# A change to a kernel

A Trainium2 kernel in raw Bass. Each change is traced through the code before it is run; then its result is given, and at the end why.

## The inputs

From the reference program:

~~~python
kernel_name = 'mk_prb_d2_jaxref_r4_7cb4f4'
~~~

The reference program's inputs, by name, type and shape:

~~~text
L0_attn_input_sequence: float32 [2, 2048, 256]
L0_attn_steps_raw: float32 [64]
L0_attn_G_raw: float32 [64]
L0_attn_A_raw: float32 [64]
L0_attn_B_mat: float32 [64, 256, 2]
L0_attn_C_mat: float32 [256, 64, 2]
L0_attn_D_vec: float32 [256]
L0_ffn_weights: float32 [256, 256]
L0_ffn_scale: float32 [256]
L0_ffn_bias: float32 [256]
L1_attn_W_qkv: float32 [256, 768]
L1_attn_b_qkv: float32 [768]
L1_attn_W_out: float32 [256, 256]
L1_attn_b_out: float32 [256]
L1_ffn_ln1_w: float32 [256]
L1_ffn_ln2_w: float32 [256]
L1_ffn_wqkv: float32 [384, 256]
L1_ffn_wo: float32 [256, 256]
L1_ffn_gate_w: float32 [8, 256]
L1_ffn_w13: float32 [8, 1024, 256]
L1_ffn_w2: float32 [8, 256, 512]
~~~

## The kernel

This version passes the check below. Parts that the changes do not touch are left out, as marked.

~~~python
# ... lines 1 to 3 stand in the diff
ALU = mybir.AluOpType
ACT = mybir.ActivationFunctionType
AX = mybir.AxisListType
F32 = mybir.dt.float32
F32R = mybir.dt.float32r
BF16 = mybir.dt.bfloat16
ds = bass.ds
P = 128
B, L, D = 2, 2048, 256
TOK = B * L
KD = D // P
TPB = 4
BT = TPB * P
NBLK = TOK // BT
NBB = NBLK // B
# ... lines 19 to 25 left out
HEADS, HD = 16, 16
GH = 4
NG = HEADS // GH
NGB = B * NG
# ... lines 30 to 40 left out
NE, FFN = 8, 512
# ... lines 42 to 45 left out
        self.eng, self.sem, self.start, self.n = eng, sem, 0, 0
# ... lines 47 to 57 left out
def front(nc, A, M):
    with ExitStack() as ctx:
        def sb(name, shape, dt=F32):
            return ctx.enter_context(nc.sbuf_tensor(name, shape, dt))
        def sem(name):
            return nc.alloc_semaphore(name)
        NXN = 3
        OWN = 3
        x_in = sb("f_x", [P, NBLK, TPB, D])
        xn = [sb(f"f_xn{s}", [P, TPB, D]) for s in range(NXN)]
# ... lines 68 to 71 left out
        rs = sb("f_rs", [P, NBLK, TPB])
# ... lines 73 to 78 left out
        aug_r = sb("f_augr", [P, NAUG], F32R)
# ... lines 80 to 82 left out
        part = [sb(f"f_part{i}", [P, BT]) for i in range(2)]
        tr = [[M["ps"][2 * i + k] for k in range(KD)] for i in range(2)]
        bu = [M["ps"][4 + i] for i in range(2)]
        ident, xnT, f2, pw, r1, r2 = M["ident"], M["xnT"], M["f2"], M["pw"], M["r1"], M["r2"]
        s_const, s_params = sem("front_consts_loaded"), sem("front_params_loaded")
        s_x = M["s_moved"]
        s_var, s_sd, s_rs = sem("front_var_ready"), sem("front_sd_ready"), sem("front_inverse_ready")
        s_xn, s_xd, s_tr = sem("front_xn_ready"), sem("front_xn_first_ready"), sem("front_transposed")
        s_xnT, s_bu, s_f = sem("front_xnT_ready"), sem("front_bu_ready"), sem("front_bu_scaled")
        s_dve, s_exp, s_arg, s_tanh, s_cf = (sem("front_dve"), sem("front_exp"), sem("front_tanh_arg"),
                                             sem("front_tanh"), sem("front_coefs"))
        s_step, s_pool, s_pw = sem("front_matrix_ready"), sem("front_pool"), sem("front_powers_ready")
        s_aug, s_augr, s_augst = sem("front_aug_loaded"), sem("front_aug_rounded"), sem("front_aug_stored")
        x_d = A["x"].rearrange("b (n p) d -> p (b n) d", p=P)
        block = ctx.enter_context(nc.Block())
        def vector_load(eng, dst, src, done):
            with nc.allow_non_contiguous_dma(reason="a vector, one feature per partition"):
                eng.dma_start(dst, src).then_inc(done, 16)
        @block.sync
        def _(sp):
# ... lines 103 to 109 left out
            for dst, src in ((M["wa"][:, :, :], A["w_qkv"].rearrange("(k p) m -> p k m", p=P)),
# ... lines 111 to 113 left out
                sp.dma_start(dst, src).then_inc(M["s_mid_weights"], 16)
            sp.dma_start(aug[:, :], A["c_aug"]).then_inc(s_aug, 16)
            sp.wait_ge(s_augr, 1)
            sp.dma_start(M["aug_d"].rearrange("r h t -> (r h t)").rearrange("(p n) -> p n", p=P),
                         aug_r[:, :].bitcast(F32)).then_inc(s_augst, 16)
            sp.wait_ge(s_augst, 16)
        @block.gpsimd
        def _(pool):
            g = nc.gpsimd
            ch = Chain(pool, s_pool)
            pool.dma_start(ident[:, :], A["c_ident"]).then_inc(s_const, 16)
# ... lines 125 to 166 left out
        C = {n: cf[:, i:i + 1] for i, n in enumerate(
            ("e", "e1", "step", "G", "A", "sg", "S", "iS", "s2", "al", "z", "th", "c1", "c2"))}
        @block.scalar
        def _(act):
# ... lines 171 to 186 left out
            def take(n):
                b, at = n // NBB, n % NBB * BT
                for k in range(KD):
                    act.wait_ge(s_tr, n * KD + k + 1)
                    nc.scalar.activation(xnT[:, b, k, at:at + BT], tr[n % 2][k][:, :], ACT.Copy).then_inc(s_xnT, 1)
                act.wait_ge(s_bu, n + 1)
                nc.scalar.activation(f2[:, n * BT:(n + 1) * BT], bu[n % 2][:, :], ACT.Copy,
                                     scale=C["c2"]).then_inc(s_f, 1)
            act.wait_ge(s_arg, 1)
            nc.scalar.activation(C["th"], C["z"], ACT.Tanh, scale=1.0 / 1.99).then_inc(s_tanh, 1)
            deviation(0)
            deviation(1)
            act.wait_ge(s_cf, 1)
# ... lines 200 to 231 left out
        def _(dve):
# ... lines 233 to 258 left out
            ch.did(v.tensor_scalar(C["A"], par[:, 2:3], 0.0, None, ALU.max))
# ... lines 260 to 265 left out
            ch.did(v.tensor_scalar(C["S"], C["sg"], 1.0, None, ALU.add))
# ... lines 267 to 273 left out
            ch.did(v.tensor_copy(pw[:, 0, 2:3], C["iS"]))
            ch.settle()
            dve.sem_inc(s_cf, 1)
            inverse(0)
            statistics(1)
            dve.wait_ge(s_tanh, 1)
            ch.did(v.tensor_scalar(pw[:, 0, 3:4], C["th"], -1.99, 1.0, ALU.mult, ALU.add))
            ch.did(v.tensor_scalar(pw[:, 0, 1:2], C["th"], -1.99, None, ALU.mult))
            ch.settle()
            dve.sem_inc(s_step, 1)
# ... lines 284 to 339 left out
    for name, shape in (("c_mat", [P, D]), ("w_raw", [P, KD, D]), ("wa", [P, KD, 3 * D]), ("ba", [P, 4]),
                        ("bv", [P, D]), ("wb", [P, KD, 2 * D + 3 * KV * HD]), ("cos", [P, L]), ("sin", [P, L]),
                        ("cols", [P, KD, 4])):
        M[name] = ctx.enter_context(nc.sbuf_tensor("m_" + name, shape, F32))
# ... lines 344 to 347 left out
    at = HALF * j + n * HD
# ... lines 349 to 353 left out
        at = HALF * j + n * HD
# ... lines 355 to 357 left out
    at = HALF * j + DOTS
# ... lines 359 to 361 left out
    at, heads = HALF * j + DOTS, slice(j * PAIRS, (j + 1) * PAIRS)
# ... lines 363 to 365 left out
        def sb(name, shape, dt=F32):
            return ctx.enter_context(nc.sbuf_tensor(name, shape, dt))
        def sem(name):
            return nc.alloc_semaphore(name)
        ps, ident, xnT, y = M["ps"], M["ident"], M["xnT"], M["f2"]
        x_in = [sb(f"m_x{s}", [P, TPB, D]) for s in range(2)]
        x1 = [sb(f"m_x1{s}", [P, TPB, D]) for s in range(2)]
# ... lines 373 to 385 left out
        rs = sb("m_rs", [P, 2, TPB])
# ... lines 387 to 395 left out
        part = [sb(f"m_part{m}", [P, 2, BT], F32R) for m in range(NS)]
        s_w = M["s_mid_weights"]
        s_y, s_term = sem("mid_y_ready"), sem("mid_carried")
        s_x = [sem(f"mid_x_loaded{s}") for s in range(2)]
# ... lines 400 to 406 left out
        s_hi, s_xf, s_lo = sem("mid_high_part"), sem("mid_rope_ready"), sem("mid_low_part")
        s_va = sem("mid_v_ready")
        s_st = [sem(f"mid_rows_stored{s}") for s in range(2)]
        s_pst, s_vst = M["s_moved"][:NS], M["s_moved"][NS]
        s_ms, s_rsd = sem("mid_mean_square"), sem("mid_rms_ready")
        s_dve, s_act, s_zero = sem("mid_dve"), sem("mid_act"), sem("mid_zeroed")
        x_d = A["x"].rearrange("b (n p) d -> p (b n) d", p=P)
        x1_d = M["x1_d"].rearrange("(n p) d -> p n d", p=P)
        xn_d = M["xn_d"].rearrange("(n p) d -> p n d", p=P)
# ... lines 416 to 619 left out
                def high(m):
                    n = P if m < 6 else KV * HD
                    if m < 4:
                        act.wait_ge(s_pr, blk * 13 + (m + 1))
                    else:
                        act.wait_ge(s_xf, blk * 3 + (m - 3))
                    act.wait_ge(s_pst[m], blk * 16 + 16)
                    if m < 4:
                        sc.activation(part[m][:, 0, :], ps[BANK[m]][:, :], ACT.Identity,
                                      bias=ba[:, m:m + 1]).then_inc(s_hi, 1)
                    else:
                        sc.activation(part[m][0:n, 0, :], xf[(blk % 2 * NS + m) % 2][0:n, :], ACT.Copy).then_inc(s_hi, 1)
# ... lines 632 to 765 left out
STEPS = 2 * NGB
QB = 512
NQB = L // QB
# ... lines 769 to 771 left out
NPB = 16
# ... lines 773 to 805 left out
    last = [(what, k) for what, k in work if k < whole[what]]
    return first, work, last
def slot_table(work):
    at, held = {}, []
# ... lines 810 to 817 left out
def attention(nc, A, M):
    FILL = 2
    with ExitStack() as ctx:
        def sb(name, shape, dt=F32):
            return ctx.enter_context(nc.sbuf_tensor(name, shape, dt))
        def sem(name):
            return nc.alloc_semaphore(name)
        ps, ident = M["ps"], M["ident"]
# ... lines 826 to 837 left out
        zeros = sb("a_zeros", [P, FILL, DR])
        numbers = sb("a_numbers", [P, TOK // P])
# ... lines 840 to 844 left out
        s_mt = sem("att_max_pair_scored")
        s_md = sem("att_max_tile_reduced")
        s_top = sem("att_row_maxima")
        s_hi = sem("att_max_high_part")
        s_mp = sem("att_max_parts_ready")
        s_rt = sem("att_max_rows_turned")
        s_re = sem("att_max_rows_copied")
        s_mr = [sem(f"att_max_rows_stored{i}") for i in range(NQB)]
        s_sc = sem("att_pair_scored")
# ... lines 854 to 858 left out
        s_os = [sem(f"att_rows_stored{i}") for i in range(2)]
        s_dve = sem("att_dve")
        BEFORE, WORK, LAST = orders()
        HELD = slot_table(WORK)[1]
        HELD += [("pad", 0)] * (-len(HELD) % RING)
        NSC = 2 * NSP
        EX0, PV0, OE0, TT0, TE0, RT0, RE0, MP0, TOP0, MD0 = 16, NPB // GH, 1, 2, NQB, 1, NQB, 1, NQB, 512
        NL = 2 * (2 * NPROD + 2) * 16
        NMR = 2 * 16
        FILLS = 8
# ... lines 869 to 922 left out
        def _(sp):
# ... lines 924 to 946 left out
            def step(t):
                tb = t - NGB if t >= NGB else t
                b, g = tb // NG, tb % NG
                ao = M["ao_d"][t // NGB].rearrange("(k p) c -> p k c", p=P)
                for what, n in work_of(t):
                    if what == "rows":
                        rows(t, n)
                    elif what == "turn":
                        sp.wait_ge(s_te, t * NQB + (n + 1 + TE0))
# ... lines 956 to 961 stand in the diff
        @block.gpsimd
        def _(pool):
            s_z = sem("att_zeroed")
            pool.sem_inc(s_mp, MP0)
            nc.gpsimd.memset(zeros[:, :, :], 0.0).then_inc(s_z, 1)
            pool.dma_start(numbers[:, :], A["c_ids"]).then_inc(s_zs, 16)
            pool.wait_ge(s_z, 1)
            pool.wait_ge(s_zs, 16)
            nc.gpsimd.tensor_copy(zeros[:, :, D], numbers[:, 0:1].to_broadcast([P, FILL])).then_inc(s_z, 1)
            pool.wait_ge(s_z, 2)
            hs = M["hs_d"].rearrange("(n p) d -> p n d", p=P)
            def empty_rows(i):
                pool.dma_start(hs[:, i * FILL:(i + 1) * FILL, :], zeros[:, :, :]).then_inc(s_zs, 16)
            def parts(t, n):
                high, low = (mpart[:, :, c, :].rearrange("p j (h k) -> p j h k", h=PAIRS) for c in range(2))
                top = row_top[:, :, :].rearrange("p (j h) k -> p j h k", j=2)
                pool.wait_ge(s_top, t * NQB + (n + 1 + TOP0))
                pool.wait_ge(s_rt, t * NQB + (n + RT0))
                nothing = zeros[:, 0, 0:4 * GH].rearrange("p (j h k) -> p j h k", j=2, h=PAIRS)
                nc.gpsimd.tensor_tensor(high, top, nothing, ALU.add).then_inc(s_hi, 1)
                pool.wait_ge(s_hi, t * NQB + (n + 1))
                nc.gpsimd.tensor_tensor(low, top, high.bitcast(F32), ALU.subtract).then_inc(s_mp, 1)
            for n in range(AHEAD):
                parts(0, n)
            for i in range(STEPS * FILLS, HSROWS // P // FILL):
                empty_rows(i)
            def step(t):
                for what, n in work_of(t):
                    if what == "rows":
                        parts(t, n)
                    elif what == "score" and (n - SLEAD) % LOAD_EVERY == 1 and (
                            n - SLEAD) // LOAD_EVERY < len(LOADS) and t + 2 < STEPS:
                        pool.wait_ge(s_pv, t * NGR + PV0)
                        pool.wait_ge(s_sc, t * NSP + n)
                        load(pool, t + 2, LOADS[(n - SLEAD) // LOAD_EVERY])
                    elif what == "score" and (n - SLEAD) % FILL_EVERY == 4:
                        empty_rows(t * FILLS + (n - SLEAD) // FILL_EVERY)
# ... lines 999 to 1158 left out
            def step(t):
                work = work_of(t)
                slot_of = slot_table(work)[0]
                for what, n in work:
                    if what == "score":
                        exponentials(t, n, slot_of[what, n])
                    elif what == "rows":
                        rows(t, n, slot_of[what, n] % RING)
                    elif what == "value":
                        qb, kt, _ = SCORES[n * PAIRS]
                        if kt == 4 * qb + 3:
                            act.wait_ge(s_tt, t * NQB + (qb - 2 + 1 + TT0))
                            act.wait_ge(s_pv, t * NGR + (n + 1 + PV0))
                            nc.scalar.activation(o_sb[qb % 2][:, :], ps_o[:, :], ACT.Copy).then_inc(s_oe, 1)
# ... lines 1173 to 1175 left out
        def _(dve):
# ... lines 1177 to 1200 left out
            def step(t):
                work = work_of(t)
                slot_of = slot_table(work)[0]
                for what, n in work:
                    if what == "max":
                        max_pair(t, n, [(slot_of[what, n] + j) % RING for j in range(2)])
                    elif what == "turn":
                        turned = ps[slot_of[what, n] % RING].rearrange("p (j h c) -> p j h c", j=4, h=GH)
                        dve.wait_ge(s_te, t * NQB + (n + TE0))
                        dve.wait_ge(s_tt, t * NQB + (n + 1 + TT0))
                        ch.did(v.reciprocal(rec[:, :, :], turned[:, :, :, HD]))
                        ch.settle()
                        dve.wait_ge(s_os[n % 2], t * (NQB // 2 * 16) + (n // 2 * 16 + 16))
                        v.tensor_tensor(o_row[n % 2][:, :, :].rearrange("p j (h c) -> p j h c", h=GH),
                                        turned[:, :, :, 0:HD],
                                        rec[:, :, :].unsqueeze(3).to_broadcast([P, 4, GH, HD]), ALU.mult
# ... lines 1217 to 1222 stand in the diff
DR = D + 2
HSROWS = NE * TOK + NE * TR
def after(nc, A, M, out):
    with ExitStack() as ctx:
        def sb(name, shape, dt=F32):
            return ctx.enter_context(nc.sbuf_tensor(name, shape, dt))
# ... lines 1229 to 1249 stand in the diff
        first = sb("p_first", [P, TPB])
# ... lines 1251 to 1255 left out
        odds = sb("p_odds", [P, NBLK, TPB])
        den = sb("p_den", [P, TPB])
# ... lines 1258 to 1263 left out
        ids = sb("p_ids", [P, TOK // P])
# ... lines 1265 to 1267 left out
        need, end, count = (sb(f"p_{n}", [P, NE]) for n in ("need", "end", "count"))
# ... lines 1269 to 1277 stand in the diff
        s_h, s_ht, s_hT = sem("post_h_ready"), sem("post_h_turned"), sem("post_hT_ready")
        s_lt, s_lc, s_lx, s_lg = (sem("post_logits_transposed"), sem("post_logits_copied"),
                                  sem("post_logits_turned"), sem("post_logits_ready"))
        s_hk = sem("post_h_kept")
        s_st = [sem(f"post_residual_stored{s}") for s in range(2)]
        s_gap, s_odds = sem("post_logit_gap"), sem("post_odds")
        s_sel, s_pre, s_take = sem("post_experts_chosen"), sem("post_places_counted"), sem("post_places_read")
        s_place, s_sc, s_cnt = sem("post_places_ready"), sem("post_rows_scattered"), sem("post_totals_ready")
        s_dve = sem("post_dve")
        rows = [M["ao_d"][0], M["ao_d"][1], M["x1_d"], M["xn_d"]]
        rows = [d.rearrange("(n p) d -> p n d", p=P) for d in rows]
        out_v = out.rearrange("(n p) d -> p n d", p=P)
        w13_d = A["w13"].rearrange("e (k p) m -> p e k m", p=P)
# ... lines 1291 to 1293 left out
        def _(sp):
            def load(n):
                s = n % 2
                for tile, d in zip((ao[0][s], ao[1][s], x1[s], xn[s]), rows):
                    sp.dma_start(tile[:, :, :], d[:, n * TPB:(n + 1) * TPB, :]).then_inc(s_in[s], 16)
            def store(n):
                sp.dma_start(out_v[:, n * TPB:(n + 1) * TPB, :], res[n % 2][:, :, :]).then_inc(s_st[n % 2], 16)
            def expert(e):
                if e >= 2:
                    sp.wait_ge(M["s_high"], e - 1)
# ... lines 1304 to 1316 stand in the diff
                             (sums[:, 0, :], "c_sums")):
                sp.dma_start(dst, A[src]).then_inc(s_k, 16)
# ... lines 1319 to 1325 left out
            for n in range(NBLK - 2, NBLK):
                sp.wait_ge(s_xp, n + 1)
                store(n)
            for s in range(2):
                sp.wait_ge(s_st[s], NBLK // 2 * 16)
        @block.gpsimd
        def _(pool):
            g = nc.gpsimd
            g.memset(ones[:, :], 1.0).then_inc(s_one, 1)
            g.memset(lgT[:, :], 0.0).then_inc(s_one, 1)
            def scatter(n):
                pool.wait_ge(s_place, n + 1)
                for c in range(2):
# ... lines 1339 to 1362 stand in the diff
                s = n % 2
# ... lines 1364 to 1369 stand in the diff
                            ins = pe.transpose(ps[2 * a + k][:, j * P:(j + 1) * P],
                                               ao[a][s][:, j, k * P:(k + 1) * P], ident[:, :])
# ... lines 1372 to 1382 left out
            def back(n):
# ... lines 1384 to 1390 stand in the diff
                    ins = pe.matmul(ps[2][0:NE, :], gate[:, k, :], h2T[:, k, :],
# ... lines 1392 to 1405 stand in the diff
                pe.matmul(to.rearrange("p (j e) -> p j e", e=NE), ones[:, :],
                          sums[:, n, :].unsqueeze(1).to_broadcast([P, TPB, NE]), start=False, stop=False)
# ... lines 1408 to 1414 left out
            for n in range(NBLK):
                if n + 1 < NBLK:
                    front(n + 1)
# ... lines 1418 to 1426 stand in the diff
        def _(act):
# ... lines 1428 to 1440 left out
            def back(n):
                for k in range(KD):
                    act.wait_ge(s_ht, n * KD + (k + 1))
                    sc.activation(h2T[:, k, :], ps[k][:, :], ACT.Copy).then_inc(s_hT, 1)
                act.wait_ge(s_lt, n + 1)
                sc.activation(lgT[0:NE, :], ps[2][0:NE, :], ACT.Copy).then_inc(s_lc, 1)
# ... lines 1447 to 1449 left out
            def high(e):
                own = M["w13"][:, e * KD:(e + 1) * KD, :]
                act.wait_ge(M["s_w13"][e % 2], e // 2 * 16 + 16)
                sc.activation(own, own.bitcast(F32), ACT.Copy).then_inc(M["s_high"], 1)
            act.wait_ge(s_one, 1)
            turned(0)
            norm(0)
# ... lines 1457 to 1471 stand in the diff
        def _(dve):
# ... lines 1473 to 1475 left out
            def step(ins):
                ch.did(ins)
                ch.settle()
            def residual(n):
                s = n % 2
                dve.wait_ge(s_in[s], (n // 2 + 1) * 64)
                if n >= 2:
                    dve.wait_ge(s_st[s], n // 2 * 16)
                dve.wait_ge(s_pj, n * 2 + 1)
                for q in range(2):
                    two = slice(2 * q, 2 * q + 2)
                    ch.did(v.tensor_tensor(res[s][:, two, :], ps[4 + q].rearrange("p (j d) -> p j d", j=2),
                                           x1[s][:, two, :], ALU.add))
# ... lines 1489 to 1497 left out
                v.tensor_tensor(res[s][:, :, :], res[s][:, :, :], xp[:, :, :], ALU.add).then_inc(s_xp, 1)
            def norm(n):
                dve.wait_ge(s_sq, n + 1)
# ... lines 1501 to 1510 stand in the diff
                dve.wait_ge(s_lx, n + 1)
                v.tensor_copy(lg[:, :, :], ps[3].rearrange("p (j e) -> p j e", j=TPB)[:, :, 0:NE]).then_inc(s_lg, 1)
                dve.wait_ge(s_lg, n + 1)
# ... lines 1514 to 1530 left out
            def places(n):
# ... lines 1532 to 1536 left out
                dve.wait_ge(s_take, n + 1)
                step(v.tensor_reduce(posf[:, :, :], picked[:, :, :, :], AX.X, ALU.add))
                step(v.tensor_copy(pos[:, n, :, :], posf[:, :, :]))
# ... lines 1540 to 1547 stand in the diff
                step(v.tensor_tensor(count[:, :], ps[0][:, 0:NE], start[:, :], ALU.subtract))
                step(v.tensor_tensor(more[:, :, :], count[:, :].unsqueeze(2).to_broadcast([P, NE, PER]),
# ... lines 1550 to 1564 left out
            norm(0)
# ... lines 1566 to 1574 stand in the diff
            logits(NBLK - 1)
# ... lines 1576 to 1581 stand in the diff
            return ctx.enter_context(nc.sbuf_tensor(name, shape, dt))
        def sem(name):
            return nc.alloc_semaphore(name)
        ps, ident, w13, w2, pos = M["ps"], M["ident"], M["w13"], M["w2"], M["pos"]
# ... lines 1586 to 1592 stand in the diff
        y = [sb(f"e_y{r}", [P, D]) for r in range(R)]
        token = [sb(f"e_token{r}", [P, 1], mybir.dt.uint32) for r in range(R)]
        weight = [sb(f"e_weight{r}", [P, 1]) for r in range(R)]
        last = [sb(f"e_last{c}", [P, DR]) for c in range(2)]
        sum0 = sb("e_sum0", [P, D])
        ps_g, ps_u = ps[0:2], ps[2:4]
        ps_t, ps_h, ps_y = ps[4:7]
# ... lines 1600 to 1608 stand in the diff
        s_st = [sem(f"exp_results_stored{r}") for r in range(R)]
        s_add, s_ok = sem("exp_results_added"), sem("exp_addition_landed")
# ... lines 1611 to 1617 stand in the diff
        def _(sp):
            for r in range(R):
                sp.sem_inc(s_st[r], 16)
# ... lines 1621 to 1623 left out
            def load(n, s):
                sp.wait_ge(s_ht, n + 1)
                sp.wait_ge(s_tag, n + 1)
                sp.dma_start(x_in[s][:, :], hs_d[:, ds(rows_of(n), 1), :].rearrange("p o d -> p (o d)")
                             ).then_inc(s_x[s], 16)
# ... lines 1629 to 1641 left out
            sp.wait_ge(s_add, NTILES * 16)
            sp.dma_start(out[0:P, :], sum0[:, :]).then_inc(s_first, 16)
            sp.wait_ge(s_first, STORED)
# ... lines 1645 to 1656 stand in the diff
                    pool.sem_inc(s_ok, 1)
# ... lines 1658 to 1669 stand in the diff
            pe.sem_inc(s_gt, AHEAD)
            pe.sem_inc(s_dn, AHEAD)
            pe.wait_ge(M["s_high"], NE)
# ... lines 1673 to 1682 left out
            def up(n, s):
                e = expert(n)
                pe.wait_ge(s_hT, n + (1 + AHEAD))
# ... lines 1686 to 1695 stand in the diff
# ... lines 1696 to 1733 left out
# ... lines 1734 to 1742 stand in the diff
                nc.scalar.activation(hT[0][s][:, :, :].rearrange("p k t -> p (k t)"), ps_h[:, 0:D],
                                     ACT.Copy).then_inc(s_hi, 1)
# ... lines 1745 to 1767 left out
        def _(dve):
# ... lines 1769 to 1787 left out
            def result(i, n, r):
                dve.wait_ge(s_dn, n + (1 + AHEAD))
# ... lines 1790 to 1799 stand in the diff
# ... lines 1800 to 1822 left out
def program(nc, A, out):
    with ExitStack() as ctx:
        def dram(name, shape, dt=F32):
            return nc.dram_tensor(name, shape, dt).ap()
        M = {"x1_d": dram("x1_rows", (TOK, D)), "xn_d": dram("xn_rows", (TOK, D)),
             "qa_d": dram("qa_parts", (2, B * D, L), F32), "ka_d": dram("ka_parts", (2, B * D, L), F32),
             "qb_d": dram("qb_parts", (2, B * D, L), F32), "kb_d": dram("kb_parts", (2, B * KV * HD, L), F32),
             "aug_d": dram("aug_rows", (2 * SLOPED + 2, HEADS, L), F32),
             "va_d": dram("va_tiles", (TOK, HEADS * VW)), "vb_d": dram("vb_tiles", (TOK, KV * VW)),
             "hs_d": dram("expert_rows", (HSROWS, DR)),
# ... lines 1833 to 1835 left out
        M["ident"] = ctx.enter_context(nc.sbuf_tensor("ident", [P, P], F32))
        with ExitStack() as early:
            def of_both(name, shape, dt):
                return early.enter_context(nc.sbuf_tensor(name, shape, dt))
# ... lines 1840 to 1845 left out
            with ExitStack() as first:
                def sb(name, shape, dt=F32):
                    return first.enter_context(nc.sbuf_tensor(name, shape, dt))
# ... lines 1849 to 1854 left out
                M["s_moved"] = [nc.alloc_semaphore(f"x_loaded_or_parts_stored{n}") for n in range(NBLK)]
# ... lines 1856 to 1861 stand in the diff
# ... lines 1862 to 1865 left out
        M["w13"] = keep("w13", [P, NE * KD, 2 * FFN], F32R)
# ... lines 1867 to 1872 stand in the diff
    import numpy as np
# ... lines 1874 to 1896 left out
    pos = np.arange(L, dtype=np.float32)[None, :]
# ... lines 1898 to 1901 left out
    at = np.arange(HEADS).reshape(NG, PAIRS, 2).transpose(0, 2, 1).reshape(-1)
# ... lines 1903 to 1927 left out
    feed, A = {}, {}
# ... lines 1929 to 1931 left out
        A[name] = nc.dram_tensor(f"in_{name}", a.shape, _mybir.dt.from_np(a.dtype), kind="ExternalInput").ap()
# ... lines 1933 to 1936 left out
~~~

## The check

Each version is built for the chip and then run in the instruction-level simulator with its race detector on. The run must end, and the outputs must be finite and agree with the reference within bounds. A version can fail by a data race, a semaphore race, a deadlock, NaN or inf, wrong values, a read of memory that it has not written, or a refusal by the build. The simulator fills memory that was never written with NaN and refuses most reads of bytes that still belong to an earlier tile. The race detector takes semaphore waits and drains, with what follows from them, as order. Queue order serves between TensorE's matmuls and transposes, except in the row-tile case below; on another engine it does not order a compute instruction's write after an earlier compute instruction's read, whatever the distance. It also counts as data races, when nothing orders them, two engines on one PSUM bank and 32-partition quadrant, reads included; two matmuls from different row tiles of one tiling mode into one bank and quadrant; and two Pool instructions in which different Q7 cores both read or both write the same 16 partitions, the cores being counted from each operand's start partition. A wait on an engine's compute instruction covers its earlier compute instructions. Most reads of SBUF or PSUM bytes last written under another tensor's name are refused, padding included.

## Change 1, to the kernel above

~~~diff
--- before.py
+++ after.py
@@ -1,3 +1,4 @@
+import math
 from contextlib import ExitStack
 import concourse.bass as bass
 from concourse import mybir
@@ -956,6 +957,10 @@
                         sp.dma_start(ao[:, ds(b * KT + n * 4, 4), ds(g * (GH * HD), GH * HD)],
                                      o_row[n % 2][:, :, :]).then_inc(s_os[n % 2], 16)
             for t in range(STEPS):
+                if t == STEPS - 1:
+                    for o in range(2):
+                        sp.wait_ge(s_os[o], (STEPS - 2) * NQB // 2 * 16 + 16)
+                    first_rows(sp, A, M)
                 step(t)
             for o in range(2):
                 sp.wait_ge(s_os[o], STEPS * NQB // 2 * 16 + 16)
@@ -1217,6 +1222,36 @@
                                         ).then_inc(s_te, 1)
             for t in range(STEPS):
                 step(t)
+SBUF_END = 229344
+F32_BYTES = 4
+def at_top(nc, M):
+    at = SBUF_END
+    def place(name, shape, dt=F32):
+        nonlocal at
+        at -= math.prod(shape[1:]) * F32_BYTES
+        return nc.alloc_sbuf_tensor_at(name, shape, dt, offset=at)
+    M["rows0"] = [place(f"t_rows{i}", [P, TPB, D]) for i in range(4)]
+    M["w_post"] = [place(f"t_w{i}", [P, KD, D]) for i in range(2)]
+    M["bo"], M["ln2"], M["gate"] = place("t_bo", [P, D]), place("t_ln2", [P, D]), place("t_gate", [P, KD, NE])
+    M["top"] = at
+    at = SBUF_END
+    M["low"] = place("t_w13low", [P, NE * KD, 2 * FFN], F32R)
+def first_rows(eng, A, M):
+    for tile, d in zip(M["rows0"], (M["ao_d"][0], M["ao_d"][1], M["x1_d"], M["xn_d"])):
+        eng.dma_start(tile[:, :, :], d.rearrange("(n p) d -> p n d", p=P)[:, 0:TPB, :]).then_inc(M["s_in"][0], 16)
+    for dst, src in ((M["w_post"][0][:, :, :], A["w_out"].rearrange("(k p) m -> p k m", p=P)),
+                     (M["w_post"][1][:, :, :], A["wo"].rearrange("(k p) m -> p k m", p=P)),
+                     (M["gate"][:, :, :], A["gate"].rearrange("(k p) m -> p k m", p=P)),
+                     (M["ln2"][:, :], A["ln2"].partition_broadcast(P)),
+                     (M["bo"][:, :], A["b_out"].partition_broadcast(P))):
+        eng.dma_start(dst, src).then_inc(M["s_w_post"], 16)
+def low_slot(e):
+    return (NE - 1) * KD - e * KD
+def low_of(eng, A, M, e):
+    at = low_slot(e)
+    eng.dma_start(M["low"][:, at:at + KD, :].bitcast(F32),
+                  A["w13"].rearrange("e (k p) m -> p e k m", p=P)[:, e, :, :]).then_inc(M["s_moved"][e], 16)
+OWN_LOW = 2
 TR = P
 NTILES = TOK * 2 // TR + NE
 PER = TOK // TR
@@ -1229,21 +1264,18 @@
         def sem(name):
             return nc.alloc_semaphore(name)
         ps, ident, pos = M["ps"], M["ident"], M["pos"]
-        ao = [[sb(f"p_ao{a}{s}", [P, TPB, D]) for s in range(2)] for a in range(2)]
-        x1 = [sb(f"p_x1{s}", [P, TPB, D]) for s in range(2)]
-        xn = [sb(f"p_xn{s}", [P, TPB, D]) for s in range(2)]
+        ao = [[M["rows0"][a], sb(f"p_ao{a}", [P, TPB, D])] for a in range(2)]
+        x1 = [M["rows0"][2], sb("p_x1", [P, TPB, D])]
+        xn = [M["rows0"][3], sb("p_xn", [P, TPB, D])]
         aoT = [sb(f"p_aoT{a}", [P, KD, BT]) for a in range(2)]
-        w = [sb(f"p_w{a}", [P, KD, D]) for a in range(2)]
-        bo = sb("p_bo", [P, D])
+        w, bo, ln2, gate = M["w_post"], M["bo"], M["ln2"], M["gate"]
         xp = sb("p_xp", [P, TPB, D])
         res = [sb(f"p_res{s}", [P, TPB, D]) for s in range(2)]
         sq = sb("p_sq", [P, TPB, D], BF16)
-        h2 = sb("p_h2", [P, TPB, D])
         h2T = sb("p_h2T", [P, KD, BT])
-        row = [[sb(f"p_row{c}{s}", [P, TPB, DR]) for s in range(2)] for c in range(2)]
+        NROW = 3
+        row = [[sb(f"p_row{c}{s}", [P, TPB, DR]) for s in range(NROW)] for c in range(2)]
         ms, msv, sd, rs = (sb(f"p_{n}", [P, TPB]) for n in ("ms", "msv", "sd", "rs"))
-        ln2 = sb("p_ln2", [P, D])
-        gate = sb("p_gate", [P, KD, NE])
         lgT = sb("p_lgT", [P, BT])
         lg, ranked, masked = (sb(f"p_{n}", [P, TPB, NE]) for n in ("lg", "ranked", "masked"))
         top = [sb(f"p_top{c}", [P, TPB]) for c in range(2)]
@@ -1269,9 +1301,9 @@
         past, skip = (sb(f"p_{n}", [P, NTILES, NE]) for n in ("past", "skip"))
         et, sk, tr = (sb(f"p_{n}", [P, NTILES]) for n in ("et", "sk", "tr"))
         tiny = sb("p_tiny", [P, 1])
-        s_w, s_one = sem("post_weights_loaded"), sem("post_ones_and_zeros")
+        s_w, s_one = M["s_w_post"], sem("post_ones_and_zeros")
         s_k = sem("post_consts_loaded")
-        s_in = [sem(f"post_rows_loaded{s}") for s in range(2)]
+        s_in = M["s_in"]
         s_at, s_aoT = sem("post_attention_turned"), sem("post_aoT_ready")
         s_pj, s_xp = sem("post_projected"), sem("post_residual_ready")
         s_sq, s_ms, s_sd = sem("post_squares_summed"), sem("post_mean_square"), sem("post_rms_ready")
@@ -1304,13 +1336,6 @@
                 sp.dma_start(M["w13"][:, e * KD:(e + 1) * KD, :].bitcast(F32), w13_d[:, e, :, :]
                              ).then_inc(M["s_w13"][e % 2], 16)
                 sp.dma_start(M["w2"][:, e * FT:(e + 1) * FT, :], w2_d[:, e, :, :]).then_inc(M["s_w2"], 16)
-            load(0)
-            for dst, src in ((w[0][:, :, :], A["w_out"].rearrange("(k p) m -> p k m", p=P)),
-                             (w[1][:, :, :], A["wo"].rearrange("(k p) m -> p k m", p=P)),
-                             (gate[:, :, :], A["gate"].rearrange("(k p) m -> p k m", p=P)),
-                             (ln2[:, :], A["ln2"].partition_broadcast(P)),
-                             (bo[:, :], A["b_out"].partition_broadcast(P))):
-                sp.dma_start(dst, src).then_inc(s_w, 16)
             load(1)
             for dst, src in ((rank[:, :], "c_rank"), (upper[:, :], "c_upper"), (start[:, :], "c_start"),
                              (ids[:, :], "c_ids"), (steps[:, :, :], "c_steps"), (tiles[:, :], "c_tiles"),
@@ -1339,24 +1364,25 @@
                     for j in range(TPB):
                         pool.indirect_dma_start(
                             out=M["hs_d"], out_offset=bass.IndirectOffsetOnAxis(ap=pos[:, n, c, j:j + 1], axis=0),
-                            in_=row[c][n % 2][:, j, :], in_offset=None).then_inc(s_sc, 16)
+                            in_=row[c][n % NROW][:, j, :], in_offset=None).then_inc(s_sc, 16)
             for n in range(NBLK):
                 if n >= 2:
                     scatter(n - 2)
-                    pool.wait_ge(s_sc, (n - 1) * 2 * TPB * 16)
+                if n >= NROW:
+                    pool.wait_ge(s_sc, (n - NROW + 1) * 2 * TPB * 16)
                 if n == 0:
                     pool.wait_ge(s_k, 7 * 16)
                     pool.wait_ge(s_xp, 1)
                     g.tensor_copy(M["res0"][:, :], res[0][:, 0, :]).then_inc(s_hk, 1)
+                for c in range(2):
+                    g.tensor_copy(row[c][n % NROW][:, :, D], ids[:, n * TPB:(n + 1) * TPB]).then_inc(s_hk, 1)
                 pool.wait_ge(s_h, n + 1)
-                for c in range(2):
-                    g.tensor_copy(row[c][n % 2][:, :, D], ids[:, n * TPB:(n + 1) * TPB]).then_inc(s_hk, 1)
-                    g.tensor_copy(row[c][n % 2][:, :, 0:D], h2[:, :, :]).then_inc(s_hk, 1)
+                g.tensor_copy(row[1][n % NROW][:, :, 0:D], row[0][n % NROW][:, :, 0:D]).then_inc(s_hk, 1)
             for n in range(NBLK - 2, NBLK):
                 scatter(n)
             pool.wait_ge(s_sc, NBLK * 2 * TPB * 16)
         def kept(n):
-            return 1 + 4 * (n + 1)
+            return 1 + 3 * (n + 1)
         @block.tensor
         def _(pe):
             def front(n):
@@ -1364,6 +1390,8 @@
                 pe.wait_ge(s_in[s], (n // 2 + 1) * 64)
                 if n >= 2:
                     pe.wait_ge(s_lg, n - 1)
+                if n >= 3:
+                    pe.wait_ge(s_take, n - 2)
                 for a in range(2):
                     for k in range(KD):
                         for j in range(TPB):
@@ -1384,7 +1412,7 @@
                 pe.wait_ge(s_h, n + 1)
                 for k in range(KD):
                     for j in range(TPB):
-                        ins = pe.transpose(ps[k][:, j * P:(j + 1) * P], h2[:, j, k * P:(k + 1) * P], ident[:, :])
+                        ins = pe.transpose(ps[k][:, j * P:(j + 1) * P], row[0][n % NROW][:, j, k * P:(k + 1) * P], ident[:, :])
                     ins.then_inc(s_ht, 1)
                 pe.wait_ge(s_hT, n * KD + KD)
                 for k in range(KD):
@@ -1392,14 +1420,15 @@
                                     start=(k == 0), stop=(k == KD - 1))
                 ins.then_inc(s_lt, 1)
                 pe.wait_ge(s_lc, n + 1)
-                if n >= 1:
-                    pe.wait_ge(s_take, n)
+                taken = n if n == NBLK - 1 else n - 1
+                if taken >= 1:
+                    pe.wait_ge(s_take, taken)
                 for j in range(TPB):
                     ins = pe.transpose(ps[3][:, j * P:(j + 1) * P], lgT[:, j * P:(j + 1) * P], ident[:, :])
                 ins.then_inc(s_lx, 1)
             def places(n):
                 pe.wait_ge(s_sel, n + 1)
-                pe.wait_ge(s_lg, min(n + 2, NBLK) if n >= NBLK - 1 else n + 1)
+                pe.wait_ge(s_lg, n + 2 if n < NBLK - 2 else n + 1)
                 to = ps[3][:, 0:TPB * NE]
                 chosen = sel[:, n, :, :].rearrange("p j e -> p (j e)")
                 pe.matmul(to, upper[:, :], chosen, start=True, stop=False)
@@ -1418,9 +1447,11 @@
                 if n == 1:
                     pe.wait_ge(s_k, 7 * 16)
                     pe.wait_ge(s_one, 2)
+                if n < NBLK - 1:
+                    back(n)
                 if n >= 1:
                     places(n - 1)
-                back(n)
+            back(NBLK - 1)
             places(NBLK - 1)
             pe.matmul(ps[0][:, 0:NE], ones[:, :], sums[:, NBLK, :], start=True, stop=True).then_inc(s_cnt, 1)
         @block.scalar
@@ -1457,15 +1488,19 @@
             for n in range(NBLK):
                 if n + 1 < NBLK:
                     turned(n + 1)
-                if n >= 1:
-                    high(n - 1)
+                if n < NBLK - 1:
+                    back(n)
                 if n >= 1:
                     odds_of(n - 1)
                     if n + 1 < NBLK:
                         sc.activation(tiny[:, :], ones[:, 0:1], ACT.Sqrt)
-                back(n)
+                    high(n - 1)
                 if n + 1 < NBLK:
                     norm(n + 1)
+                if n == NBLK - 2:
+                    for e in range(OWN_LOW):
+                        low_of(act, A, M, e)
+            back(NBLK - 1)
             odds_of(NBLK - 1)
             high(NE - 1)
         @block.vector
@@ -1501,10 +1536,10 @@
                 v.tensor_scalar(msv[:, :], ms[:, :], 1.0 / D, LN_EPS, ALU.mult, ALU.add).then_inc(s_ms, 1)
                 dve.wait_ge(s_sd, n + 1)
                 step(v.reciprocal(rs[:, :], sd[:, :]))
-                if n >= 1:
-                    dve.wait_ge(s_hk, kept(n - 1))
+                if n >= NROW:
+                    dve.wait_ge(s_sc, (n - NROW + 1) * 2 * TPB * 16)
                 for j in range(TPB):
-                    ins = v.scalar_tensor_tensor(h2[:, j, :], xp[:, j, :], rs[:, j:j + 1], ln2[:, :],
+                    ins = v.scalar_tensor_tensor(row[0][n % NROW][:, j, 0:D], xp[:, j, :], rs[:, j:j + 1], ln2[:, :],
                                                  ALU.mult, ALU.mult)
                 ins.then_inc(s_h, 1)
             def logits(n):
@@ -1540,8 +1575,8 @@
                 dve.wait_ge(s_odds, n + 1)
                 dve.wait_ge(s_hk, kept(n))
                 step(v.tensor_scalar(den[:, :], odds[:, n, :], 1.0, None, ALU.add))
-                step(v.reciprocal(row[0][n % 2][:, :, D + 1], den[:, :]))
-                v.tensor_tensor(row[1][n % 2][:, :, D + 1], odds[:, n, :], row[0][n % 2][:, :, D + 1],
+                step(v.reciprocal(row[0][n % NROW][:, :, D + 1], den[:, :]))
+                v.tensor_tensor(row[1][n % NROW][:, :, D + 1], odds[:, n, :], row[0][n % NROW][:, :, D + 1],
                                 ALU.mult).then_inc(s_place, 1)
             def table():
                 dve.wait_ge(s_cnt, 1)
@@ -1566,9 +1601,9 @@
             dve.wait_ge(s_k, 7 * 16)
             for n in range(NBLK - 1):
                 residual(n + 1)
+                logits(n)
                 if n >= 1:
                     places(n - 1)
-                logits(n)
                 norm(n + 1)
                 select(n)
             places(NBLK - 2)
@@ -1576,6 +1611,12 @@
             select(NBLK - 1)
             places(NBLK - 1)
             table()
+            for i in range(OWN_LOW * KD):
+                dve.wait_ge(M["s_moved"][i // KD], M["raw"][i // KD])
+                dve.wait_ge(M["s_high"], i // KD + 1)
+                part = M["low"][:, low_slot(i // KD) + i % KD, :]
+                v.tensor_tensor(part, part.bitcast(F32), M["w13"][:, i, :].bitcast(F32),
+                                ALU.subtract).then_inc(M["s_low"], 1)
 def experts(nc, A, M, out):
     with ExitStack() as ctx:
         def sb(name, shape, dt=F32):
@@ -1586,7 +1627,7 @@
         R = 4
         x_in = [sb(f"e_x{s}", [P, DR]) for s in range(2)]
         hT = [[sb(f"e_hT{c}{s}", [P, KD, P], F32R) for s in range(2)] for c in range(2)]
-        low = sb("e_w13low", [P, NE * KD, 2 * FFN], F32R)
+        low = M["low"]
         si = [sb(f"e_silu{s}", [P, FFN]) for s in range(2)]
         g = [sb(f"e_g{s}", [P, FFN]) for s in range(2)]
         gT = [sb(f"e_gT{s}", [P, FT, P]) for s in range(2)]
@@ -1600,9 +1641,7 @@
         s_x = [sem(f"exp_rows_loaded{s}") for s in range(2)]
         s_tag = sem("exp_tokens_kept")
         s_ht, s_hi, s_hT = sem("exp_rows_turned"), sem("exp_hT_high_ready"), sem("exp_hT_ready")
-        s_raw, s_low = M["s_moved"], sem("exp_w13_low_ready")
-        RAW = [M["moved"][e] + 16 for e in range(NE)]
-        w13_d = A["w13"].rearrange("e (k p) m -> p e k m", p=P)
+        s_raw, s_low = M["s_moved"], M["s_low"]
         s_up, s_si, s_g = sem("exp_up_ready"), sem("exp_silu_ready"), sem("exp_product_ready")
         s_gt, s_gT = sem("exp_product_turned"), sem("exp_gT_ready")
         s_dn, s_y = sem("exp_down_ready"), sem("exp_result_weighted")
@@ -1611,7 +1650,6 @@
         s_last, s_first = sem("exp_first_rows_gathered"), sem("exp_first_rows_summed_then_stored")
         SUMMED, STORED = 2, 18
         AHEAD = 2
-        OWN_LOW = 2
         hs_d = M["hs_d"].rearrange("(n p) d -> p n d", p=P)
         block = ctx.enter_context(nc.Block())
         @block.sync
@@ -1645,12 +1683,19 @@
         @block.gpsimd
         def _(pool):
             pool.sem_inc(s_ok, R)
-            pool.wait_ge(s_low, OWN_LOW * KD)
             for i in range(OWN_LOW * KD, NE * KD):
-                pool.wait_ge(s_raw[i // KD], RAW[i // KD])
-                nc.gpsimd.tensor_tensor(low[:, i, :], low[:, i, :].bitcast(F32), w13[:, i, :].bitcast(F32),
+                pool.wait_ge(s_raw[i // KD], M["raw"][i // KD])
+                part = low[:, low_slot(i // KD) + i % KD, :]
+                nc.gpsimd.tensor_tensor(part, part.bitcast(F32), w13[:, i, :].bitcast(F32),
                                         ALU.subtract).then_inc(s_low, 1)
             for n in range(NTILES):
+                if n == NTILES - 1:
+                    for r in range(R):
+                        pool.wait_ge(s_st[r], NTILES // R * 16 + 16)
+                    for c in range(2):
+                        pool.indirect_dma_start(
+                            out=last[c][:, :], out_offset=None, in_=M["hs_d"],
+                            in_offset=bass.IndirectOffsetOnAxis(ap=pos[:, 0, c, 0:1], axis=0)).then_inc(s_last, 16)
                 pool.wait_ge(s_y, n + 1 + AHEAD)
                 if n >= 1:
                     pool.wait_ge(s_add, n * 16)
@@ -1658,12 +1703,6 @@
                 pool.indirect_dma_start(
                     out=out, out_offset=bass.IndirectOffsetOnAxis(ap=token[n % R][:, :], axis=0),
                     in_=y[n % R][:, :], in_offset=None, compute_op=ALU.add).then_inc(s_add, 16)
-            for r in range(R):
-                pool.wait_ge(s_st[r], NTILES // R * 16 + 16)
-            for c in range(2):
-                pool.indirect_dma_start(
-                    out=last[c][:, :], out_offset=None, in_=M["hs_d"],
-                    in_offset=bass.IndirectOffsetOnAxis(ap=pos[:, 0, c, 0:1], axis=0)).then_inc(s_last, 16)
         @block.tensor
         def _(pe):
             pe.sem_inc(s_ht, AHEAD)
@@ -1686,10 +1725,10 @@
                 pe.wait_ge(s_g, n + 1)
                 pe.wait_ge(s_low, e * KD + KD)
                 for k in range(KD):
-                    for c, of in ((0, w13), (0, low), (1, w13)):
+                    for c, of, at in ((0, w13, e * KD + k), (0, low, low_slot(e) + k), (1, w13, e * KD + k)):
                         for part, bank in enumerate((ps_g[s], ps_u[s])):
                             ins = pe.matmul(bank[:, :], hT[c][s][:, k, :],
-                                            of[:, ds(e * KD + k, 1), part * FFN:(part + 1) * FFN].rearrange(
+                                            of[:, ds(at, 1), part * FFN:(part + 1) * FFN].rearrange(
                                                 "p o m -> p (o m)"), start=(k == 0 and c == 0 and of is w13),
                                             stop=(k == KD - 1 and c == 1))
                 ins.then_inc(s_up, 1)
@@ -1734,9 +1773,11 @@
             down(n + 1, 1)
         @block.scalar
         def _(act):
-            for e in range(NE):
-                act.dma_start(low[:, e * KD:(e + 1) * KD, :].bitcast(F32), w13_d[:, e, :, :]).then_inc(s_raw[e], 16)
             act.sem_inc(s_gT, AHEAD)
+            for s in range(2):
+                act.wait_ge(s_x[s], 16)
+            for e in range(OWN_LOW, NE):
+                low_of(act, A, M, e)
             def rows(n, s):
                 act.wait_ge(s_ht, n + (1 + AHEAD))
                 act.wait_ge(s_up, n + 1)
@@ -1790,10 +1831,6 @@
                 dve.wait_ge(s_st[r], i * 16 + 16)
                 dve.wait_ge(s_ok, n + 1)
                 v.tensor_scalar(y[r][:, :], ps_y[:, 0:D], weight[r][:, :], None, ALU.mult).then_inc(s_y, 1)
-            for i in range(OWN_LOW * KD):
-                dve.wait_ge(s_raw[i // KD], RAW[i // KD])
-                v.tensor_tensor(low[:, i, :], low[:, i, :].bitcast(F32), w13[:, i, :].bitcast(F32),
-                                ALU.subtract).then_inc(s_low, 1)
             low_rows(0, 0)
             for n in range(2):
                 tags(0, n, n, n)
@@ -1856,6 +1893,9 @@
                 front(nc, A, M)
                 middle(nc, A, M)
                 M["moved"] = [16 + NBLK * 16] * (NBLK - 1) + [16 + NBLK * 32]
+            at_top(nc, M)
+            M["s_in"] = [nc.alloc_semaphore(f"post_rows_loaded{i}") for i in range(2)]
+            M["s_w_post"] = nc.alloc_semaphore("post_weights_loaded")
             attention(nc, A, M)
         def keep(name, shape, dt=F32):
             return ctx.enter_context(nc.sbuf_tensor(name, shape, dt))
@@ -1867,6 +1907,8 @@
         M["w2"] = keep("w2", [P, NE * FT, D])
         M["s_w13"] = [nc.alloc_semaphore(f"w13_loaded{i}") for i in range(2)]
         M["s_high"], M["s_w2"] = nc.alloc_semaphore("w13_high_ready"), nc.alloc_semaphore("w2_loaded")
+        M["s_low"] = nc.alloc_semaphore("w13_low_ready")
+        M["raw"] = [M["moved"][e] + 16 for e in range(NE)]
         after(nc, A, M, out)
         experts(nc, A, M, out)
 def constants():
~~~

### Trace

1. Hunks in order.
- `import math`.
- Attention SP: before `step(15)`, a wait on both `s_os`, then `first_rows`.
- `at_top` places `t_rows0..3`, `t_w0/1`, `t_bo`, `t_ln2`, `t_gate` from 229344 down, and `t_w13low` over them. `low_of` and `low_slot` are added.
- `after` tensors: slot 0 rows and weights come from the top, `h2` goes, `row` gets three slots. `s_w` and `s_in` come from `M`.
- SP of `after` drops `load(0)` and the weight loads.
- Pool: slot `n % NROW`, a later `s_sc` wait, three `s_hk` increments per block.
- PE: `front` gains an `s_take` wait, and `back` comes before `places`.
- ScalarE: reordered, with low loads at n = 6.
- VectorE: `norm` waits on `s_sc`, `logits` comes before `places`, and four low parts are computed at the end.
- `experts`: `low` comes from the top with reversed slots, Pool gathers earlier, and ScalarE loads experts 2..7.
- `program`: new semaphores and `M["raw"]`.

2. First rows. TOK = 4096, NBLK = 8, NQB = 4, NGB = 8, STEPS = 16. The wait value is 14*2*16+16 = 464, which is steps 0..13. Could a store of step 14 fill in for one of step 13? VectorE waits `s_os[n % 2] >= t*32 + n//2*16 + 16` before it rewrites `o_row`, and SP waits on `s_te` before each store. One store per parity is therefore in flight, and 464 cannot be borrowed. The attention rows read are tokens 0..511, batch 0, written by steps 0..3 and 8..11. They have landed.

3. Top layout in bytes. rows0: 225248, 221152, 217056, 212960. w: 210912, 208864. bo 207840, ln2 206816, gate 206752. Low starts at 229344-65536 = 163808. Expert 0 has slots 14 and 15, from 221152 up (rows0[0], [1]). Expert 1 has 212960..221152 (rows0[2], [3]). Expert 2 has 204768..212960 (the weights). Attention's own top is in left-out lines, so its distance from 206752 cannot be formed. In `after`, the visible kept tensors are w13 65536 and w2 32768. The large `p_` tensors come to 16384+8192+4096+8192+2048+4096+24768 = 67776. The remaining small tables leave ample room below 206752.

4. Low loads in `after`. At n = 6 ScalarE issues them after `norm(7)`. Do they overwrite rows still being read? Slot 0 last serves block 6. `turned(7)` follows PE's block 7 transposes, which come after block 6's. `norm(7)` needs residual 7 from VectorE, behind residual 6. The exact waits of `norm` are left out, but its input `xp` of block 7 implies them. VectorE later waits on `M["s_moved"]` and on `s_high` 1 or 2, after `high(e)` has rounded w13. The write and the read use the one name `t_w13low`.

5. Bank 3 in `after`. At trip n PE runs front(n+1), back(n), places(n-1). For n = 3, front(4) waits `s_lg >= 3` and `s_take >= 2`, covering logits 2 and places 1, the last users of bank 3. `back(3)` asks for `s_take >= 2` again, and `places(2)` asks for `s_lg >= 4`, which is logits(3). At n = 7, places(6) has `s_lg >= 7`, back(7) has `s_take >= 7`, and places(7) has `s_lg >= 8`. VectorE runs residual(n+1), logits(n), places(n-1), norm(n+1), select(n), and every one of these waits is fed by something earlier. No cycle appears.

6. Pool counts. `kept(n)` = 1+3(n+1): one `res0` copy, two id copies, one feature copy. That agrees. VectorE writes columns 0:D of row[0] while Pool writes column D, which are disjoint bytes. Column D+1 is written after `kept(n)`.

7. Reuse of `row` slots. Each `scatter(n)` issues 2*TPB = 8 indirect DMAs of 16, so 128 per block, all on the one semaphore `s_sc`. The old code ran `scatter(n - 2)` and then waited `(n - 1) * 128`, which was everything issued so far. The new code waits `(n - NROW + 1) * 128` after the same scatter.
Trip n = 2: scatter(0) is issued, with no wait. Trip n = 3: scatter(1) is issued, total 256, then the wait is `s_sc >= 128`. Trip n = 5: scatters 0..3 issued, total 512, wait 384. Trip n = 7: total 768, wait 640.
Can increments of scatter(1) meet the wait meant for scatter(0)?

8. Is there an intervening wait that closes scatter(0) before scatter(1) is issued? Pool passes `s_h >= 3` at trip 2 and `s_place >= 2` at trip 3. `s_place` 2 comes from VectorE `places(1)`, in its trip 2. Its only `s_sc` wait near there is in `norm(3)`, which comes after `places(1)` in that same trip. Nothing waits on `s_sc` between the two scatters. Both sets of eight DMAs can be in flight, and 128 can be made of, say, 120 from block 0 and 8 from block 1.

9. Does the queue order them? Per the Trainium skill's DMA page, the 16 engines of a DMA finish independently, and two in-flight DMAs on one semaphore let a wait pass before the earlier one has landed; it asks for one semaphore per in-flight slot. One Pool queue therefore does not close the question. The same fault stands in VectorE `norm(3)`: `s_sc >= 128` while Pool may already have issued scatter(1), because `s_place` 2 precedes that wait. The consequence is that `row[0][0]` or `row[1][0]` may be rewritten while scatter(0) still reads it.

10. `experts`. ScalarE waits `s_x[s] >= 16` before the low loads. `load(0)` and `load(1)` need `s_ht`, preset to 2 by PE, and `s_tag`, whose preset is in left-out lines. `tags` reads what those loads bring, so that preset must exist. Pool's dropped `s_low` wait is replaced by VectorE having made those four increments in the previous block. PE uses `low_slot(e) + k` consistently, and `start` still tests `of is w13`.

11. Early gather. At n = 71 Pool waits `s_st[r] >= 18*16+16 = 304` before `s_y >= 74`. Who completes the last `s_st` is left out. Pool has issued adds only through tile 70 by then, and the old loop issued tile 71's first. If that increment depended on tile 71's add, this would hang. The name "results stored" and SP's preset point to SP stores, so no verdict rests on it.

12. Weighing. Step 7's wait is met on every run at Pool trip 3, with nothing ordering scatter(0)'s completion before scatter(1)'s increments. It comes well before the `experts` questions. The data race on `row` follows from it, but the ambiguous wait itself is the earlier fault. The forecast is a semaphore race on `s_sc`, with a data race on the `row` slots as the alternative report.

Verdict before the run: it fails with a semaphore race (chance of passing: 13 in 100).

### Result

The version failed with a data race.

~~~text
RaceCondition: Single-core race (core 0)
WRITE(p_res0) without proper synchronization with prior op READ(p_res0) which is Pool instruction #655, but this WRITE is only synchronized with Pool instructions through #654.
Prior Instruction I-31360 :  PL TensorCopy wait:S[post_residual_ready]>=1 out=[dt.float32@res0_set:[[256, 128], [1, 256]]] in=[dt.float32@p_res0_set:[[1024, 128], [1, 256]]]  update:S[post_h_kept]++1
Current Instruction I-32391 : DVE TensorTensor wait:S[post_projected]>=5 out=[dt.float32@p_res0_set:[[1024, 128], [1, 512]]] in=[dt.float32@banks_set+2048:[[4096, 128], [1, 512]], dt.float32@t_rows2_2801_set:[[1024, 128], [1, 512]]] op=AluOpType.add  update:S[post_dve]++1
~~~

## Trying a fix

VectorE's write waits `post_projected` >= 5, so n = 2: `residual(2)` rewrites `res[0]`, unordered with Pool #655, the `M["res0"]` copy of `res[0][:, 0, :]`. Pool coverage reaches only #654. Before the change, `norm(1)` waited `kept(0)`, whose first `s_hk` increment is that copy, before `residual(2)`. The change replaced it with an `s_sc` wait from n = 3. `s_st` covers only the SP store. `residual` therefore needs `s_hk` >= 1; that wait keeps the new `norm` free.
Steps 7 to 9 also stand: Pool issues `scatter(n - 2)` before waiting for `(n - NROW + 1) * 128`, so uncounted increments can mix in, also at `norm`'s wait. At trip n, exactly n - 2 scatters precede `scatter(n - 2)`; waiting first counts them all.

~~~diff
--- before.py
+++ after.py
@@ -1367,8 +1367,8 @@
                             in_=row[c][n % NROW][:, j, :], in_offset=None).then_inc(s_sc, 16)
             for n in range(NBLK):
+                if n >= NROW:
+                    pool.wait_ge(s_sc, (n - NROW + 1) * 2 * TPB * 16)
                 if n >= 2:
                     scatter(n - 2)
-                if n >= NROW:
-                    pool.wait_ge(s_sc, (n - NROW + 1) * 2 * TPB * 16)
                 if n == 0:
                     pool.wait_ge(s_k, 7 * 16)
@@ -1517,4 +1517,5 @@
                 if n >= 2:
                     dve.wait_ge(s_st[s], n // 2 * 16)
+                    dve.wait_ge(s_hk, 1)
                 dve.wait_ge(s_pj, n * 2 + 1)
                 for q in range(2):
~~~

The copy's own increment now precedes the rewrite, and Pool needs only `s_xp` >= 1 and the constants to reach it, so no cycle forms. Each `s_sc` wait counts every scatter issued by then; `norm`'s equal count is safe because the next scatter's increments follow the counted ones. Slot reuse still follows block n - 3. A later fault may remain hidden in the low loads, the early gather or left-out lines; it weighs moderately. Chance of passing: 77 in 100.

The patched version passed the check.

The pass confirms that the patched lines, together, leave no reported race; the patched version was not run on a chip. The `s_hk` wait cures the reported fault without undoing the change. The `scatter` hunk was not tested alone, so no run shows the need for it; that rests on the count in steps 7 and 8. It gives up an overlap: in trips 3 to 7 Pool issues the next block's scatter only once the earlier ones have landed. All three `row` slots stay.

## Why change 1 failed

The rule: no queue order spans two engines, so a write on one comes after a read on another only through a semaphore wait or what follows from one. `norm`'s old wait on `s_hk` was there for `h2` and protected `res[0]` only by the way. The Trainium skill's architecture page calls unsynchronised access to one memory a real hazard, so a chip could copy block 2's values, finished or not, into `res0`; whether the timing does so was not run.

The trace in hindsight. Step 6 fell short. It checked that `kept(n)` still counts and named "one `res0` copy", but never asked which wait kept `res[0]` intact for that copy. Step 1 recorded only that "`norm` waits on `s_sc`", without listing what the removed wait had covered. Walking VectorE's trips 0 and 1 with `res[n % 2]` would have shown `residual(2)` with no earlier wait on `s_hk`.

Step 12 ranked the `s_sc` wait only against the race on `row` and the `experts` questions. Its forecast of a semaphore race was false: `residual(2)` runs in VectorE's trip 1, before `places(1)` and `norm(3)` in trip 2. The arithmetic of steps 7 and 8 holds: 256 issued against a wait for 128, on one semaphore. The failing run stopped at the other race, so no run reported that fault.

To carry over. When a wait is dropped, lowered or moved later, as when a buffer is removed or given more slots, list every earlier instruction that the wait covered. For each one, find what now orders it before the next write of the bytes it reads and before the next access to the bytes it writes.
